# A change to a kernel

A Trainium2 kernel in raw Bass. Each change is traced through the code before it is run; then its result is given, and at the end why.

## The inputs

From the reference program:

~~~python
kernel_name = 'mk_decoder_preln_d1_seqx_r8_06e241'
~~~

The reference program's inputs, by name, type and shape:

~~~text
x: float32 [32, 64, 256]
ctx_1024: float32 [32, 64, 128]
L0_attn_Wq: float32 [256, 2048]
L0_attn_Wk: float32 [256, 2048]
L0_attn_Wv: float32 [256, 2048]
L0_attn_Ww: float32 [256, 2048]
L0_attn_cq: float32 [2048, 4]
L0_attn_ck: float32 [2048, 4]
L0_attn_cv: float32 [2048, 4]
L0_attn_Wf1: float32 [256, 128]
L0_attn_Wf2: float32 [128, 2048]
L0_attn_Wb: float32 [256, 16]
L0_attn_Wg1: float32 [256, 128]
L0_attn_Wg2: float32 [128, 2048]
L0_attn_bg2: float32 [2048]
L0_attn_norm_w: float32 [128]
L0_attn_Wo: float32 [2048, 256]
L0_xattn_Wq: float32 [256, 2048]
L0_xattn_Wk: float32 [128, 2048]
L0_xattn_Wv: float32 [128, 2048]
L0_xattn_Wo: float32 [2048, 256]
L0_xattn_gq: float32 [128]
L0_xattn_gk: float32 [128]
L0_ffn_gate_w: float32 [8, 256]
L0_ffn_expert_w: float32 [8, 256, 256]
L0_ffn_expert_b: float32 [8, 256]
~~~

## The kernel

This version passes the check below. Parts that the changes do not touch are left out, as marked.

~~~python
from contextlib import ExitStack, contextmanager
import numpy as np
import concourse.bass as bass
from concourse import mybir
F32 = mybir.dt.float32
BF16 = mybir.dt.bfloat16
ALU = mybir.AluOpType
ACT = mybir.ActivationFunctionType
AX = mybir.AxisListType
P = 128
B, T, HID = 32, 64, 256
TOKENS = B * T
CDIM = 128
H = 16
KH = HID // P
PAIRS = TOKENS // P
G = 512
NP = G // P
NS = G // T
GROUPS = TOKENS // G
UNITS = GROUPS * H
TAPS = 4
E = 8
# ... lines 24 to 26 left out
SCALE = float(P) ** -0.5
FAR = float(np.exp(70.0))
HALVES = [T >> n for n in range(1, 7)]
LEVELS = len(HALVES) + 1
W_Q, W_K, W_V, W_W = (n * KH * P for n in range(4))
W_F2 = 4 * KH * P
W_G2 = W_F2 + P
# ... lines 34 to 41 stand in the diff
    mid = T // 2
    after = same & (s % T >= mid) & (s <= t)
    before = same & (s % T < mid) & (s > t)
    span = after.astype(np.float32) - before.astype(np.float32)
    causal = (same & (s <= t)).astype(np.float32)
    earlier = np.tril(np.ones((E, E), np.float32), -1).reshape(1, E * E).repeat(P, axis=0)
    return np.concatenate([np.eye(P, dtype=np.float32), span, causal, earlier], axis=1)
# ... lines 49 to 56 left out
    tables.append(np.concatenate([np.zeros((P, P), bool), np.eye(P, dtype=bool)], axis=1))
    return np.stack(tables).astype(np.float32)
@contextmanager
def stage_semaphores(nc):
    with ExitStack() as ctx:
        used = []
        def sem(name):
            used.append(ctx.enter_context(nc.semaphore(name)))
            return used[-1]
        yield sem
        with nc.Block() as block:
            @block.sync
# ... lines 69 to 75 stand in the diff
        def sem(name):
            return sems(f"{tag}_{name}")
        stats = sb("stats", [P, PAIRS, 6])
        moments = sb("moments", [P, PAIRS, 2])
        eps = sb("eps", [P, 1])
# ... lines 81 to 84 left out
        loaded = sem("loaded")
# ... lines 86 to 92 left out
        kept = sem("kept")
        block = ctx.enter_context(nc.Block())
        @block.sync
        def _(sp):
# ... lines 97 to 102 stand in the diff
            if load is not None:
                dve.wait_ge(loaded, 16 * len(load))
            for p in range(PAIRS):
                dve.bn_stats(stats[:, p, :], x_all[:, p, :]).then_inc(stats_done, 1)
# ... lines 107 to 122 left out
        def _(act):
            act.wait_ge(eps_set, 1)
            act.wait_ge(moments_done, 1)
            act.activation(std[:], moments[:, :, 1], ACT.Sqrt, bias=eps[:]).then_inc(std_done, 1)
# ... lines 127 to 132 left out
        def _(pe):
# ... lines 134 to 142 left out
def lowrank_block(nc, sems, xT_all, f1T, g1T, beta, Wf1g1, Wb, ident, small):
    with ExitStack() as ctx:
        def sb(name, shape, dt=F32):
            return ctx.enter_context(nc.sbuf_tensor(name, shape, dt))
        def sem(name):
            return sems(name)
# ... lines 149 to 156 left out
        block = ctx.enter_context(nc.Block())
        @block.tensor
        def _(pe):
# ... lines 160 to 177 left out
        def _(act):
            for g in range(GROUPS):
                cols = slice(g * G, (g + 1) * G)
                act.wait_ge(low_done, g + 1)
                act.activation(bT[:, cols], banks[2][0:H, :], ACT.Sigmoid).then_inc(bT_kept, 1)
                act.copy(f1T[:, cols], banks[0][:]).then_inc(low_kept, 1)
        @block.vector
        def _(dve):
            for g in range(GROUPS):
                dve.wait_ge(low_done, g + 1)
                dve.tensor_copy(g1T[:, g * G:(g + 1) * G], banks[1][:]).then_inc(low_kept, 1)
            dve.wait_ge(beta_turned, 1)
            dve.tensor_copy(beta.rearrange("p g h q -> p g q h"),
                            beta_ps[:].rearrange("p (g q) h -> p g q h", g=GROUPS)).then_inc(beta_done, 1)
def gsa_block(nc, sems, w_heads, x_all, xT_all, f1T, g1T, beta, Wo, consts, far_flag):
    ident, span, causal = consts
    with ExitStack() as ctx:
        def sb(name, shape, dt=F32):
            return ctx.enter_context(nc.sbuf_tensor(name, shape, dt))
        def psum(name, shape, dt=F32):
            return ctx.enter_context(nc.psum_tensor(name, shape, dt))
        def sem(name):
            return sems(name)
        hw = [sb(f"head_weights{i}", [P, W_HEAD]) for i in range(2)]
# ... lines 202 to 212 left out
        v_tok = [sb(f"v_tok{i}", [P, G]) for i in range(2)]
        qk = sb("qk", [P, G])
        score = sb("score", [P, G])
# ... lines 216 to 221 left out
        o_chan = sb("o_chan", [P, G])
        ones = sb("ones", [P, P])
        half = sb("half", [P, 1])
# ... lines 225 to 235 left out
        smax = sb("smax", [P, NP])
        nmax = sb("nmax", [P, NP])
        Z = sb("Z", [P, NP])
        Zeps = [sb(f"Zeps{i}", [P, NP]) for i in range(2)]
        ssq = sb("ssq", [P, NP])
# ... lines 241 to 243 left out
        bank0, bank1, bank2, bank3, bank4, bank5 = (psum(f"bank{n}", [P, G]) for n in range(6))
        outacc = [psum(f"outacc{n}", [P, 2, HID]) for n in range(2)]
# ... lines 246 to 253 left out
        S = {n: sem(n) for names in primed.values() for n in names.split()}
        weights_in = [sem(f"weights_in{i}") for i in range(2)]
        consts_set = sem("consts_set")
# ... lines 257 to 260 left out
        block = ctx.enter_context(nc.Block())
        CONV = TAPS - 1
        def prime(eng, who):
            for n in primed[who].split():
                eng.sem_inc(S[n], 1)
        def done(n, times=1):
            return times * (n + 1) + 1
        def before(n, times=1):
            return times * n + 1
        def two_before(n):
            return n
        def run_units(eng, front, merged, group_start=None, group_end=None):
# ... lines 273 to 284 left out
        def pc(t, p):
            return t[:, p * P:(p + 1) * P]
        @block.sync
        def _(sp):
            def load(n, h, par):
                sp.dma_start(hw[par][:], w_heads[h]).then_inc(weights_in[par], 16)
# ... lines 291 to 311 left out
            def front(n, par):
                pool.wait_ge(S["gx"], before(n))
                pool.tensor_copy(f1[:], f1T[:, bass.ts(n // H, G)]).then_inc(S["f1_s"], 1)
                pool.wait_ge(weights_in[par], 16 * (n // 2 + 1))
                pool.wait_ge(S["gate_th"], before(n))
                pool.tensor_tensor(hbias[:], hw[par][:, W_BIAS:W_BIAS + 1], half[:], ALU.mult)\
                    .then_inc(S["hbias_s"], 1)
# ... lines 319 to 342 left out
            def f_q(n, par):
                pe.wait_ge(weights_in[par], 16 * (n // 2 + 1))
                pe.wait_ge(S["convv"], before(n, CONV))
                project(n, par, bank0, W_Q, "xq")
            def f_k(n, par):
                pe.wait_ge(S["convw"], before(n, CONV))
                project(n, par, bank1, W_K, "xk")
            def f_v(n, par):
                pe.wait_ge(S["convq"], done(n, CONV))
                project(n, par, bank0, W_V, "xv")
# ... lines 353 to 601 left out
            def front(n, par):
                f_convq(n, par)
                f_convk(n, par)
                f_convv(n, par)
                f_glog(n, par)
                f_convw(n, par)
                f_convq(n + 1, 1 - par)
# ... lines 609 to 637 left out
                dve.tensor_tensor(score[:], bank2[:], expD[:], ALU.mult).then_inc(S["score_s"], 1)
                dve.wait_ge(S["score_s"], done(a))
                dve.tensor_reduce(smax[:], pairs(score), AX.X, ALU.max).then_inc(S["smax_s"], 1)
# ... lines 641 to 687 left out
def gsa_general_block(nc, sems, w_heads, tables_dram, x_all, x_view, xT_all, f1T, g1T, beta, Wo, consts, far_flag,
                      always=False):
    ident, _, _ = consts
# ... lines 691 to 698 left out
    start, at = {}, 0
# ... lines 700 to 703 left out
    def through(i, section, step, level=0):
# ... lines 705 to 707 left out
    with ExitStack() as ctx:
        def sb(name, shape, dt=F32):
            return ctx.enter_context(nc.sbuf_tensor(f"n_{name}", shape, dt))
        def psum(name, shape, dt=F32):
            return ctx.enter_context(nc.psum_tensor(f"n_{name}", shape, dt))
        def sem(name):
            return sems(f"n_{name}")
        hw = sb("head_weights", [P, W_HEAD])
# ... lines 716 to 721 left out
        ones = sb("ones", [P, P])
        half, l2eps, hbias = (sb(n, [P, 1]) for n in ("half", "l2eps", "hbias"))
        zeros = sb("zeros", [P, G], BF16)
        lnw, rw, coef, smax, nmax, Z, Zeps, ssq, y, lny, rho = (
            sb(n, [P, NP]) for n in "lnw rw coef smax nmax Z Zeps ssq y lny rho".split())
        bank = [psum(f"bank{n}", [P, G]) for n in range(6)]
        outacc = [psum(f"outacc{n}", [P, 2, HID]) for n in range(2)]
        turn = sem("turn")
# ... lines 730 to 732 left out
        consts_set = sem("consts_set")
        group_out = sem("group_out")
        block = ctx.enter_context(nc.Block())
        def pc(t, p):
            return t[:, p * P:(p + 1) * P]
        def pairs(t):
            return t[:].rearrange("p (q c) -> p q c", q=NP)
        def when_far(eng, units, first=None):
# ... lines 741 to 761 left out
            def first():
                pool.sem_inc(turn, 1)
                pool.memset(ones[:], 1.0).then_inc(consts_set, 1)
                pool.memset(half[:], 0.5).then_inc(consts_set, 1)
                pool.memset(l2eps[:], L2EPS).then_inc(consts_set, 1)
                pool.memset(zeros[:], 0.0).then_inc(consts_set, 1)
                pool.wait_ge(consts_set, 4)
# ... lines 769 to 849 left out
        def _(act):
            def units():
                act.wait_ge(consts_set, 4)
                with act.Fori(0, UNITS) as i:
# ... lines 854 to 877 left out
                    for p in range(NP):
                        last = act.activation(pc(probs, p), pc(score, p), ACT.Exp, bias=nmax[:, p:p + 1],
                                              scale=SCALE, accum_out=Z[:, p:p + 1])
# ... lines 881 to 896 left out
        def _(dve):
            def first():
                dve.sem_inc(group_out, 1)
                dve.wait_ge(x_back, 16)
# ... lines 901 to 909 left out
            def unit(i):
# ... lines 911 to 928 left out
                with dve.Fori(0, LEVELS) as level:
# ... lines 930 to 934 left out
                    dve.wait_ge(turn, ahead(i, "scores", "decayed", level))
                    dve.tensor_tensor(part[:], bank[2][:], decay[:], ALU.mult).then_inc(turn, 1)
                    dve.wait_ge(turn, ahead(i, "scores", "summed", level))
                    dve.tensor_tensor(score[:], score[:], part[:], ALU.add).then_inc(turn, 1)
                dve.wait_ge(turn, ahead(i, "softmax", "smax"))
                dve.tensor_reduce(smax[:], pairs(score), AX.X, ALU.max).then_inc(turn, 1)
                dve.wait_ge(turn, ahead(i, "softmax", "nmax"))
                dve.tensor_scalar(nmax[:], smax[:], -SCALE, None, ALU.mult).then_inc(turn, 1)
                dve.wait_ge(turn, ahead(i, "softmax", "Zeps"))
# ... lines 944 to 957 left out
                for p in range(NP):
                    last = dve.tensor_scalar(pc(o_tok, p), pc(bank[4], p), rho[:, p:p + 1], None, ALU.mult)
                last.then_inc(turn, 1)
                dve.wait_ge(turn, ahead(i, "outputs", "o_chan"))
# ... lines 962 to 996 stand in the diff
                act.wait_ge(turned, g + 1)
# ... lines 998 to 1006 stand in the diff
        def psum(name, shape, dt=F32):
            return ctx.enter_context(nc.psum_tensor(f"x_{name}", shape, dt))
# ... lines 1009 to 1047 stand in the diff
            for n in primed[who].split():
                eng.sem_inc(S[n], 1)
        def done(n, times=1):
# ... lines 1051 to 1064 stand in the diff
            return t[:, p * P:(p + 1) * P]
        def over(t, n):
            return t.unsqueeze(2).broadcast_to([P, NP, n])
        @block.sync
        def _(sp):
            def load(n, h, par):
# ... lines 1071 to 1274 stand in the diff
        def sb(name, shape, dt=F32):
            return ctx.enter_context(nc.sbuf_tensor(f"e_{name}", shape, dt))
        def psum(name, shape, dt=F32):
            return ctx.enter_context(nc.psum_tensor(f"e_{name}", shape, dt))
        def sem(name):
            return sems(f"e_{name}")
        xg = [sb(f"xg{i}", [P, KH, G]) for i in range(2)]
# ... lines 1282 to 1289 left out
        Z = sb("Z", [P, NP])
# ... lines 1291 to 1296 left out
        bias = [psum(f"bias{i}", [P, 2, HID]) for i in range(2)]
        primed = {
            "tensor": "logit gatesT_x bias_x y_x",
            "scalar": "exps gatesT_s",
            "vector": "logits_s above_s ties_s tied_s beats_s rank_s top_s shifted_s chosen_s Z_s rZ_s gates_s "
                      "biased y_s",
# ... lines 1303 to 1309 stand in the diff
        def prime(eng, who):
            for n in primed[who].split():
                eng.sem_inc(S[n], 1)
        def done(n, times=1):
            return times * (n + 1) + 1
        def before(n, times=1):
            return times * n + 1
        def over(t, n):
# ... lines 1318 to 1325 stand in the diff
                    .then_inc(stored, 16)
            sp.wait_ge(stored, 16 * GROUPS)
        @block.gpsimd
        def _(pool):
            prime(pool, "gpsimd")
            with pool.Fori(0, GROUPS // 2) as m:
                for par in range(2):
                    g = 2 * m + par
                    pool.wait_ge(S["y_x"], before(g, YS))
                    pool.tensor_copy(xg[par][:], xT_all[:, :, bass.ts(g, G)]).then_inc(S["xg_s"], 1)
# ... lines 1336 to 1342 stand in the diff
                    pe.wait_ge(S["xg_s"], done(g))
                    pe.wait_ge(S["logits_s"], before(g))
                    for p in range(NP):
                        for k in range(KH):
                            last = pe.matmul(small[:, p, :], xg[par][:, k, p * P:(p + 1) * P], gate_w[:, k, :],
                                             start=(k == 0), stop=(k == KH - 1))
# ... lines 1349 to 1372 left out
        def _(act):
            prime(act, "scalar")
            with act.Fori(0, GROUPS) as g:
                act.wait_ge(S["shifted_s"], done(g))
                act.wait_ge(S["chosen_s"], before(g))
                act.activation(ex[:], shifted[:], ACT.Exp).then_inc(S["exps"], 1)
                act.wait_ge(S["gatesT_x"], done(g))
                act.wait_ge(S["bias_x"], before(g))
                act.copy(gatesT[:], gT[:]).then_inc(S["gatesT_s"], 1)
# ... lines 1382 to 1388 stand in the diff
            with dve.Fori(0, GROUPS) as g:
                dve.wait_ge(S["logit"], done(g))
                dve.wait_ge(S["shifted_s"], before(g))
                dve.tensor_copy(logits[:], small[:]).then_inc(S["logits_s"], 1)
# ... lines 1393 to 1401 left out
                dve.tensor_reduce(rank[:], above[:], AX.X, ALU.add).then_inc(S["rank_s"], 1)
                dve.tensor_reduce(top[:], logits[:], AX.X, ALU.max).then_inc(S["top_s"], 1)
                dve.wait_ge(S["top_s"], done(g))
                dve.wait_ge(S["exps"], before(g))
                dve.tensor_tensor(shifted[:], logits[:], over(top[:], E), ALU.subtract).then_inc(S["shifted_s"], 1)
                dve.wait_ge(S["exps"], done(g))
# ... lines 1408 to 1411 left out
                dve.tensor_reduce(Z[:], chosen[:], AX.X, ALU.add).then_inc(S["Z_s"], 1)
                dve.wait_ge(S["Z_s"], done(g))
                dve.reciprocal(rZ[:], Z[:]).then_inc(S["rZ_s"], 1)
                dve.wait_ge(S["rZ_s"], done(g))
# ... lines 1416 to 1436 left out
def decoder_layer(nc, ins, outs):
    with ExitStack() as ctx:
        def sb(name, shape, dt=F32):
            return ctx.enter_context(nc.sbuf_tensor(name, shape, dt))
        x_all = sb("x_all", [P, PAIRS, HID])
        cst = sb("cst", [P, 3 * P + E * E])
        lower = cst[:, 3 * P:3 * P + E * E]
        ident, span, causal = cst[:, 0:P], cst[:, P:2 * P], cst[:, 2 * P:3 * P]
        far_flag = sb("far_flag", [1, 1], mybir.dt.int32)
        x_view = ins["x"].rearrange("b t c -> (b t) c").rearrange("(q p) c -> p q c", p=P)
        o_view = outs[0].rearrange("b t c -> (b t) c").rearrange("(q p) c -> p q c", p=P)
        with ExitStack() as stage:
            sems = stage.enter_context(stage_semaphores(nc))
            def st(name, shape, dt=F32):
                return stage.enter_context(nc.sbuf_tensor(name, shape, dt))
            xT_all = st("xT_all", [P, KH, TOKENS + G])
# ... lines 1453 to 1457 left out
            Wo = st("Wo", [P, H * HID])
            norm_w = st("norm_w", [P, 1])
            layernorm_block(nc, sems, "ln1", x_all, xT_all, ident, load=[
                (cst[:], ins["consts"]), (x_all[:], x_view), (Wf1g1[:], ins["Wf1g1"]), (Wb[:], ins["Wb"]),
                (norm_w[:], ins["norm_w"]), (Wo[:], ins["Wo"])])
            lowrank_block(nc, sems, xT_all, f1T, g1T, beta[:, 0:GROUPS], Wf1g1, Wb, ident, None)
            wo_scaled = sems("wo_scaled")
            with nc.Block() as block:
                @block.vector
                def _(dve):
                    dve.tensor_scalar(Wo[:], Wo[:], norm_w[:], None, ALU.mult).then_inc(wo_scaled, 1)
                @block.gpsimd
                def _(pool):
                    pool.memset(xT_all[:, :, TOKENS:TOKENS + G], 0.0).then_inc(wo_scaled, 1)
                    pool.memset(f1T[:, TOKENS:TOKENS + G], 0.0).then_inc(wo_scaled, 1)
                    pool.memset(g1T[:, TOKENS:TOKENS + G], 0.0).then_inc(wo_scaled, 1)
                    pool.memset(beta[:, GROUPS:GROUPS + 1], 0.0).then_inc(wo_scaled, 1)
            gsa_block(nc, sems, ins["w_heads"], x_all, xT_all, f1T, g1T, beta[:], Wo, (ident, span, causal),
                      far_flag)
            with stage_semaphores(nc) as general_sems:
                gsa_general_block(nc, general_sems, ins["w_heads"], ins["tables"], x_all, x_view, xT_all, f1T, g1T,
                                  beta[:], Wo, (ident, span, causal), far_flag)
        with ExitStack() as stage:
            sems = stage.enter_context(stage_semaphores(nc))
            def st(name, shape, dt=F32):
                return stage.enter_context(nc.sbuf_tensor(name, shape, dt))
# ... lines 1484 to 1508 stand in the diff
        rows = w.shape[0]
        return w.reshape(rows // P, P, H, P).transpose(2, 1, 0, 3).reshape(H, P, -1)
    conv = np.stack([a[f"L0_attn_c{n}"].reshape(H, P, TAPS) for n in "qkv"] +
                    [a["L0_attn_cv"].reshape(H, P, TAPS)], axis=2).reshape(H, P, 4 * TAPS)
    w_heads = np.concatenate(
        [by_head(a[f"L0_attn_W{n}"]) for n in "qkvw"] + [by_head(a["L0_attn_Wf2"]), by_head(a["L0_attn_Wg2"]),
         conv, a["L0_attn_bg2"].reshape(H, P, 1)], axis=2)
    f1g1 = np.stack([a["L0_attn_Wf1"].reshape(KH, P, P), a["L0_attn_Wg1"].reshape(KH, P, P)], axis=2)
    return {
        "x": a["x"],
        "consts": shape_constants(),
        "tables": level_tables(),
        "w_heads": w_heads,
        "Wf1g1": f1g1.transpose(1, 0, 2, 3),
# ... lines 1523 to 1529 stand in the diff
        "experts": a["L0_ffn_expert_w"].reshape(E, KH, P, HID).transpose(2, 1, 0, 3),
        "expert_b": a["L0_ffn_expert_b"],
        "Wo": a["L0_attn_Wo"].reshape(H, P, HID).transpose(1, 0, 2).reshape(P, H * HID),
# ... lines 1533 to 1546 left out
~~~

## The check

Each version is built for the chip and then run in the instruction-level simulator with its race detector on. The run must end, and the outputs must be finite and agree with the reference within bounds. A version can fail by a data race, a semaphore race, a deadlock, NaN or inf, wrong values, a read of memory that it has not written, or a refusal by the build. The simulator fills memory that was never written with NaN and refuses most reads of bytes that still belong to an earlier tile. The race detector takes semaphore waits and drains, with what follows from them, as order. Queue order serves between TensorE's matmuls and transposes, except in the row-tile case below; on another engine it does not order a compute instruction's write after an earlier compute instruction's read, whatever the distance. It also counts as data races, when nothing orders them, two engines on one PSUM bank and 32-partition quadrant, reads included; two matmuls from different row tiles of one tiling mode into one bank and quadrant; and two Pool instructions in which different Q7 cores both read or both write the same 16 partitions, the cores being counted from each operand's start partition. A wait on an engine's compute instruction covers its earlier compute instructions. Most reads of SBUF or PSUM bytes last written under another tensor's name are refused, padding included.

## Change 1, to the kernel above

~~~diff
--- before.py
+++ after.py
@@ -34,8 +34,8 @@
 W_CONV = W_G2 + P
 W_BIAS = W_CONV + 4 * TAPS
 W_HEAD = W_BIAS + 1
-X_Q, X_K, X_V = 0, KH * P, KH * P + P
-X_HEAD = KH * P + 2 * P
+X_Q, X_K = 0, KH * P
+X_HEAD = KH * P + P
 def shape_constants():
     s, t = np.meshgrid(np.arange(P), np.arange(P), indexing="ij")
     same = (s // T) == (t // T)
@@ -69,7 +69,7 @@
             def _(sp):
                 for s in used:
                     sp.sem_clear(s)
-def layernorm_block(nc, sems, tag, x_all, xT_all, ident, load=None):
+def layernorm_block(nc, sems, tag, x_all, xT_all, ident, load=None, prefetch=(), prefetched=None):
     with ExitStack() as ctx:
         def sb(name, shape, dt=F32):
             return ctx.enter_context(nc.sbuf_tensor(f"{tag}_{name}", shape, dt))
@@ -97,6 +97,8 @@
             if load is not None:
                 for dst, src in load:
                     sp.dma_start(dst, src).then_inc(loaded, 16)
+            for dst, src in prefetch:
+                sp.dma_start(dst, src).then_inc(prefetched, 16)
         @block.vector
         def _(dve):
             dve.memset(eps[:], EPS).then_inc(eps_set, 1)
@@ -962,35 +964,40 @@
                 dve.scalar_tensor_tensor(out=o_chan[:], in0=gate[:], scalar=1.0, in1=bank[5][:], op0=ALU.add,
                                          op1=ALU.mult).then_inc(turn, 1)
             when_far(dve, units, first)
-def context_block(nc, sems, ctx_all, ctxT, gqk, xT_pad, ident, load):
+def context_block(nc, sems, ctx_all, ctxT, gq_gk, gqk, WvT, Wo, xT_pad, ident, loaded, loaded_count):
     with ExitStack() as ctx:
         def sem(name):
             return sems(name)
         banks = [ctx.enter_context(nc.psum_tensor(f"ctx_turned{k}", [P, G], F32)) for k in range(2)]
-        gq_gk = ctx.enter_context(nc.sbuf_tensor("gq_gk", [P, 2], F32))
-        loaded = sem("ctx_loaded")
+        WvWo = [ctx.enter_context(nc.psum_tensor(f"WvWo{k}", [P, 2, HID], F32)) for k in range(2)]
         turned = sem("ctx_turned")
         kept = sem("ctx_kept")
         gqk_done = sem("gqk_done")
         padded = sem("ctx_padded")
+        product = sem("WvWo_product")
+        product_kept = sem("WvWo_kept")
         block = ctx.enter_context(nc.Block())
-        @block.sync
-        def _(sp):
-            for dst, src in load:
-                sp.dma_start(gq_gk[:] if dst is None else dst, src).then_inc(loaded, 16)
         @block.gpsimd
         def _(pool):
             pool.memset(ctxT[:, TOKENS:TOKENS + G], 0.0).then_inc(padded, 1)
             pool.memset(xT_pad, 0.0).then_inc(padded, 1)
         @block.tensor
         def _(pe):
-            pe.wait_ge(loaded, 16 * len(load))
+            pe.wait_ge(loaded, loaded_count)
             for g in range(GROUPS):
                 if g >= 2:
                     pe.wait_ge(kept, g - 1)
                 for p in range(NP):
                     last = pe.transpose(banks[g % 2][:, p * P:(p + 1) * P], ctx_all[:, g * NP + p, :], ident)
                 last.then_inc(turned, 1)
+            for m in range(H // 2):
+                if m >= 2:
+                    pe.wait_ge(product_kept, m - 1)
+                for n in range(2):
+                    h = 2 * m + n
+                    last = pe.matmul(WvWo[m % 2][:, n, :], WvT[:, h, :], Wo[:, h * HID:(h + 1) * HID],
+                                     start=True, stop=True)
+                last.then_inc(product, 1)
         @block.scalar
         def _(act):
             for g in range(GROUPS):
@@ -998,9 +1005,13 @@
                 act.copy(ctxT[:, g * G:(g + 1) * G], banks[g % 2][:]).then_inc(kept, 1)
         @block.vector
         def _(dve):
-            dve.wait_ge(loaded, 16 * len(load))
+            dve.wait_ge(loaded, loaded_count)
             dve.tensor_tensor(gqk[:], gq_gk[:, 0:1], gq_gk[:, 1:2], ALU.mult).then_inc(gqk_done, 1)
-def cross_block(nc, sems, w_heads, x_all, xT_all, ctxT, gqk, Wo, ident):
+            for m in range(H // 2):
+                dve.wait_ge(product, m + 1)
+                dve.tensor_copy(Wo[:, 2 * m * HID:(2 * m + 2) * HID], WvWo[m % 2][:].rearrange("p a c -> p (a c)"))\
+                    .then_inc(product_kept, 1)
+def cross_block(nc, sems, w_heads, x_all, xT_all, ctx_all, ctxT, gqk, WvWo, ident):
     with ExitStack() as ctx:
         def sb(name, shape, dt=F32):
             return ctx.enter_context(nc.sbuf_tensor(f"x_{name}", shape, dt))
@@ -1009,39 +1020,39 @@
         def sem(name):
             return sems(f"x_{name}")
         hw = [sb(f"head_weights{i}", [P, X_HEAD]) for i in range(2)]
-        ctxg = sb("ctxg", [P, G])
+        xg = sb("xg", [P, KH, G])
+        ctxTg = sb("ctxTg", [P, G])
+        ctxg = sb("ctxg", [P, NP, CDIM])
+        squares = sb("squares", [P, G])
+        k_tok = sb("k_tok", [P, G])
+        q_tok = sb("q_tok", [P, G])
+        k = sb("k_chan", [P, G])
         q = sb("q_chan", [P, G])
-        q2 = sb("q2", [P, G])
-        ksq = sb("ksq", [P, G])
-        k_tok = sb("k_tok", [P, G])
-        k = sb("k_chan", [P, G])
-        v_tok = sb("v_tok", [P, G])
         score = sb("score", [P, NP, T])
         probs = sb("probs", [P, NP, T])
         wide = sb("wide", [P, NP, P])
         wide_chan = sb("wide_chan", [P, G])
-        o_chan = sb("o_chan", [P, G])
-        ones = sb("ones", [P, 1])
+        pc_chan = sb("pc_chan", [P, G])
         eps = sb("eps", [P, 1])
         zeros = sb("zeros", [P, G], BF16)
-        ssk = sb("ssk", [P, NP])
-        ln2 = sb("ln2", [P, 2, NP])
-        rk_rq = sb("rk_rq", [P, 2, NP])
-        rq = sb("rq", [P, NP])
+        ssk, lnk, rk = sb("ssk", [P, NP]), sb("lnk", [P, NP]), sb("rk", [P, NP])
+        ssq, lnq, rq = sb("ssq", [P, NP]), sb("lnq", [P, NP]), sb("rq", [P, NP])
         smax = sb("smax", [P, NP])
         Z = sb("Z", [P, NP])
         rZ = sb("rZ", [P, NP])
-        bank0, bank1, bank2, bank3, bank4, bank5 = (psum(f"bank{n}", [P, G]) for n in range(6))
+        k_raw, q_raw, kT, qT, scores_ps, out_ps = (
+            psum(n, [P, G]) for n in ("k_raw", "q_raw", "kT", "qT", "scores_ps", "out_ps"))
         outacc = [psum(f"outacc{n}", [P, 2, HID]) for n in range(2)]
         primed = {
-            "tensor": "xq xk xv qss kT scores probsT o wo",
-            "scalar": "q_s q2_s ksq_s lnk lnq rkq exps wide_chan_s o_chan_s v_s k_s",
-            "vector": "score_s smax_s sub_s Z_s rZ_s wide_s k_tok_s rq_s",
-            "gpsimd": "ctxg_s",
+            "tensor": "k_x q_x turned_x scores_x probsT_x pc_x wo_x",
+            "scalar": "ssk_s lnk_s rk_s ssq_s lnq_s rq_s k_s exps wide_chan_s pc_chan_s",
+            "vector": "q_s k_tok_s q_tok_s smax_s sub_s Z_s rZ_s wide_s",
         }
         S = {n: sem(n) for names in primed.values() for n in names.split()}
         weights_in = [sem(f"weights_in{i}") for i in range(2)]
         consts_set = sem("consts_set")
+        group_in = sem("group_in")
+        group_ctx_in = sem("group_ctx_in")
         group_out = sem("group_out")
         block = ctx.enter_context(nc.Block())
         def prime(eng, who):
@@ -1051,14 +1062,15 @@
             return times * (n + 1) + 1
         def before(n, times=1):
             return times * n + 1
-        def run_units(eng, front, merged, group_start=None, group_end=None):
-            front(0, 0)
+        def run_units(eng, first, second, merged, group_start=None, group_end=None):
+            first()
+            second()
             with eng.Fori(0, GROUPS) as g:
                 if group_start is not None:
                     group_start(g)
-                with eng.Fori(0, H // 2) as j:
+                with eng.Fori(0, H // 2) as i:
                     for par in range(2):
-                        merged(g * H + j * 2 + par, j * 2 + par, par)
+                        merged(g * H + i * 2 + par, i * 2 + par, par)
                 if group_end is not None:
                     group_end(g)
         def pc(t, p):
@@ -1071,204 +1083,203 @@
                 sp.dma_start(hw[par][:], w_heads[h]).then_inc(weights_in[par], 16)
             load(0, 0, 0)
             load(1, 1, 1)
-            with sp.Fori(0, UNITS // 2 - 1) as m:
+            with sp.Fori(0, UNITS // 2) as m:
                 for par in range(2):
                     n = 2 * m + par
-                    sp.wait_ge(S["xv"], done(n))
+                    sp.wait_ge(S["q_x"], done(n))
                     load(n + 2, (n + 2) % H, par)
-            sp.wait_ge(S["xv"], done(UNITS - 2))
-            load(UNITS, 0, 0)
         @block.gpsimd
         def _(pool):
-            prime(pool, "gpsimd")
-            pool.memset(ones[:], 1.0).then_inc(consts_set, 1)
             pool.memset(eps[:], EPS).then_inc(consts_set, 1)
             pool.memset(zeros[:], 0.0).then_inc(consts_set, 1)
             pool.memset(wide[:], 0.0).then_inc(consts_set, 1)
-            def front(n, par):
-                pool.wait_ge(S["xv"], before(n))
-                pool.tensor_copy(ctxg[:], ctxT[:, bass.ts(n // H, G)]).then_inc(S["ctxg_s"], 1)
-            def merged(i, h, par):
-                front(i + 1, 1 - par)
-            run_units(pool, front, merged)
+            with pool.Fori(0, GROUPS) as g:
+                pool.wait_ge(S["k_x"], before(g * H))
+                pool.tensor_copy(ctxTg[:], ctxT[:, bass.ts(g, G)]).then_inc(group_in, 1)
+                pool.wait_ge(S["q_x"], before(g * H))
+                pool.tensor_copy(xg[:], xT_all[:, :, bass.ts(g, G)]).then_inc(group_in, 1)
+                pool.wait_ge(S["pc_x"], before(g * H))
+                pool.tensor_copy(ctxg[:], ctx_all[:, bass.ts(g, NP), :]).then_inc(group_ctx_in, 1)
+            pool.wait_ge(S["k_x"], before(UNITS))
+            pool.tensor_copy(ctxTg[:], ctxT[:, TOKENS:TOKENS + G]).then_inc(group_in, 1)
+            pool.wait_ge(S["q_x"], before(UNITS))
+            pool.tensor_copy(xg[:], xT_all[:, :, TOKENS:TOKENS + G]).then_inc(group_in, 1)
         @block.tensor
         def _(pe):
             prime(pe, "tensor")
-            pe.wait_ge(consts_set, 4)
-            def f_q(n, par):
+            pe.wait_ge(consts_set, 3)
+            def project_k(n, par):
                 pe.wait_ge(weights_in[par], 16 * (n // 2 + 1))
-                pe.wait_ge(S["lnq"], before(n))
-                for kk in range(KH):
-                    last = pe.matmul(bank0[:], hw[par][:, X_Q + kk * P:X_Q + (kk + 1) * P],
-                                     xT_all[:, kk, bass.ts(n // H, G)], start=(kk == 0), stop=(kk == KH - 1))
-                last.then_inc(S["xq"], 1)
-            def f_k(n, par):
-                pe.wait_ge(S["ctxg_s"], done(n))
+                pe.wait_ge(group_in, 2 * (n // H + 1))
                 pe.wait_ge(S["k_tok_s"], before(n))
                 for p in range(NP):
-                    last = pe.matmul(pc(bank1, p), pc(ctxg, p), hw[par][:, X_K:X_K + P], start=True, stop=True)
-                last.then_inc(S["xk"], 1)
-            def f_v(n, par):
-                pe.wait_ge(S["v_s"], before(n))
-                for p in range(NP):
-                    last = pe.matmul(pc(bank4, p), pc(ctxg, p), hw[par][:, X_V:X_V + P], start=True, stop=True)
-                last.then_inc(S["xv"], 1)
-            def f_qss(n, par):
-                pe.wait_ge(S["q2_s"], done(n))
-                pe.wait_ge(S["q_s"], done(n))
-                for p in range(NP):
-                    last = pe.matmul(bank0[:, p:p + 1], pc(q2, p), ones[:], start=True, stop=True)
-                last.then_inc(S["qss"], 1)
-            def f_kT(n, par):
-                pe.wait_ge(S["k_tok_s"], done(n))
-                pe.wait_ge(S["k_s"], before(n))
-                for p in range(NP):
-                    last = pe.transpose(pc(bank3, p), pc(k_tok, p), ident)
-                last.then_inc(S["kT"], 1)
-            def front(n, par):
-                f_q(n, par)
-                f_k(n, par)
-                f_v(n, par)
-                f_qss(n, par)
-                f_kT(n, par)
-            def merged(i, h, par):
-                n, npar = i + 1, 1 - par
-                pe.wait_ge(S["k_s"], done(i))
-                pe.wait_ge(S["q_s"], done(i))
-                pe.wait_ge(S["o_chan_s"], before(i))
+                    last = pe.matmul(pc(k_raw, p), pc(ctxTg, p), hw[par][:, X_K:X_K + P], start=True, stop=True)
+                last.then_inc(S["k_x"], 1)
+            def project_q(n, par):
+                pe.wait_ge(S["q_tok_s"], before(n))
+                for p in range(NP):
+                    for kk in range(KH):
+                        last = pe.matmul(pc(q_raw, p), xg[:, kk, p * P:(p + 1) * P],
+                                         hw[par][:, X_Q + kk * P:X_Q + (kk + 1) * P],
+                                         start=(kk == 0), stop=(kk == KH - 1))
+                last.then_inc(S["q_x"], 1)
+            def turn(m):
+                pe.wait_ge(S["k_tok_s"], done(m))
+                pe.wait_ge(S["k_s"], before(m))
+                for p in range(NP):
+                    pe.transpose(pc(kT, p), pc(k_tok, p), ident)
+                pe.wait_ge(S["q_tok_s"], done(m))
+                pe.wait_ge(S["q_s"], before(m))
+                for p in range(NP):
+                    last = pe.transpose(pc(qT, p), pc(q_tok, p), ident)
+                last.then_inc(S["turned_x"], 1)
+            def scores(m):
+                pe.wait_ge(S["k_s"], done(m))
+                pe.wait_ge(S["q_s"], done(m))
+                pe.wait_ge(S["sub_s"], before(m))
                 for p in range(NP):
                     for half in range(2):
                         at = slice(p * P + half * T, p * P + (half + 1) * T)
-                        last = pe.matmul(bank2[half * T:(half + 1) * T, p * T:(p + 1) * T], q[:, at], k[:, at],
+                        last = pe.matmul(scores_ps[half * T:(half + 1) * T, p * T:(p + 1) * T], q[:, at], k[:, at],
                                          start=True, stop=True)
-                last.then_inc(S["scores"], 1)
-                f_q(n, npar)
-                f_k(n, npar)
-                pe.wait_ge(S["wide_s"], done(i, 2))
-                pe.wait_ge(S["wide_chan_s"], before(i))
-                for p in range(NP):
-                    last = pe.transpose(pc(bank5, p), wide[:, p, :], ident)
-                last.then_inc(S["probsT"], 1)
-                f_v(n, npar)
-                f_qss(n, npar)
-                pe.wait_ge(S["wide_chan_s"], done(i))
-                for p in range(NP):
-                    last = pe.matmul(pc(bank2, p), pc(v_tok, p), pc(wide_chan, p), start=True, stop=True)
-                last.then_inc(S["o"], 1)
-                f_kT(n, npar)
-                pe.wait_ge(S["o_chan_s"], done(i))
-                for p in range(NP):
-                    last = pe.matmul(outacc[p // 2][:, p % 2, :], pc(o_chan, p), Wo[:, bass.ts(h, HID)],
+                last.then_inc(S["scores_x"], 1)
+            def merged(j, h, par):
+                turn(j + 1)
+                project_k(j + 2, par)
+                pe.wait_ge(S["wide_s"], done(j, 2))
+                pe.wait_ge(S["pc_chan_s"], before(j))
+                for p in range(NP):
+                    last = pe.transpose(pc(out_ps, p), wide[:, p, :], ident)
+                last.then_inc(S["probsT_x"], 1)
+                project_q(j + 2, par)
+                pe.wait_ge(group_ctx_in, j // H + 1)
+                pe.wait_ge(S["wide_chan_s"], done(j))
+                for p in range(NP):
+                    last = pe.matmul(pc(out_ps, p), ctxg[:, p, :], pc(wide_chan, p), start=True, stop=True)
+                last.then_inc(S["pc_x"], 1)
+                scores(j + 1)
+                pe.wait_ge(S["pc_chan_s"], done(j))
+                for p in range(NP):
+                    last = pe.matmul(outacc[p // 2][:, p % 2, :], pc(pc_chan, p), WvWo[:, bass.ts(h, HID)],
                                      start=False, stop=False, skip_group_check=True)
-                last.then_inc(S["wo"], 1)
+                last.then_inc(S["wo_x"], 1)
+            def first():
+                project_k(0, 0)
+                project_q(0, 0)
+            def second():
+                turn(0)
+                project_k(1, 1)
+                project_q(1, 1)
+                scores(0)
             def group_start(g):
                 pe.wait_ge(group_out, g + 1)
                 for n in range(2):
                     pe.matmul(outacc[n][:].rearrange("p a c -> p (a c)"), zeros[:, 0:P], zeros[:],
                               start=True, stop=False, skip_group_check=True)
-            run_units(pe, front, merged, group_start=group_start)
+            run_units(pe, first, second, merged, group_start=group_start)
         @block.scalar
         def _(act):
             act.preload_act_table_set("natural_log_exp_and_others")
             prime(act, "scalar")
-            act.wait_ge(consts_set, 4)
-            def f_q(n, par):
-                act.wait_ge(S["xq"], done(n))
-                act.wait_ge(S["scores"], before(n))
-                act.copy(q[:], bank0[:]).then_inc(S["q_s"], 1)
-                act.wait_ge(S["qss"], before(n))
-                act.activation(q2[:], bank0[:], ACT.Square).then_inc(S["q2_s"], 1)
-            def f_ksq(n, par):
-                act.wait_ge(S["xk"], done(n))
-                act.wait_ge(S["lnk"], before(n))
-                for p in range(NP):
-                    act.activation(pc(ksq, p), pc(bank1, p), ACT.Square, accum_out=ssk[:, p:p + 1])\
-                        .then_inc(S["ksq_s"], 1)
-            def f_norms(n, par):
-                act.wait_ge(S["ksq_s"], done(n, NP))
-                act.wait_ge(S["rkq"], before(n))
-                act.activation(ln2[:, 0, :], ssk[:], ACT.Ln, bias=eps[:], scale=1.0 / P).then_inc(S["lnk"], 1)
-                act.wait_ge(S["qss"], done(n))
-                act.activation(ln2[:, 1, :], bank0[:, 0:NP], ACT.Ln, bias=eps[:], scale=1.0 / P)\
-                    .then_inc(S["lnq"], 1)
-                act.wait_ge(S["lnk"], done(n))
-                act.wait_ge(S["lnq"], done(n))
-                act.wait_ge(S["k_tok_s"], before(n))
-                act.wait_ge(S["rq_s"], before(n))
-                act.activation(rk_rq[:], ln2[:], ACT.Exp, scale=-0.5).then_inc(S["rkq"], 1)
-            def f_v(n, par):
-                act.wait_ge(S["xv"], done(n))
-                act.wait_ge(S["o"], before(n))
-                act.copy(v_tok[:], bank4[:]).then_inc(S["v_s"], 1)
-            def f_k(n, par):
-                act.wait_ge(S["kT"], done(n))
-                act.wait_ge(S["scores"], before(n))
-                act.activation(k[:], bank3[:], ACT.Copy, scale=gqk[:]).then_inc(S["k_s"], 1)
-            def front(n, par):
-                f_q(n, par)
-                f_ksq(n, par)
-                f_norms(n, par)
-                f_v(n, par)
-                f_k(n, par)
-            def merged(i, h, par):
-                n, npar = i + 1, 1 - par
-                act.wait_ge(S["sub_s"], done(i))
-                act.wait_ge(S["wide_s"], before(i, 2))
+            act.wait_ge(consts_set, 3)
+            def rms(n, raw, raw_step, ss, ln, r, ss_step, ln_step, r_step, scaled_step):
+                act.wait_ge(S[ln_step], before(n))
+                act.wait_ge(S[raw_step], done(n))
+                for p in range(NP):
+                    act.activation(pc(squares, p), pc(raw, p), ACT.Square, accum_out=ss[:, p:p + 1])\
+                        .then_inc(S[ss_step], 1)
+                act.wait_ge(S[ss_step], done(n, NP))
+                act.wait_ge(S[r_step], before(n))
+                act.activation(ln[:], ss[:], ACT.Ln, bias=eps[:], scale=1.0 / P).then_inc(S[ln_step], 1)
+                act.wait_ge(S[ln_step], done(n))
+                act.wait_ge(S[scaled_step], before(n))
+                act.activation(r[:], ln[:], ACT.Exp, scale=-0.5).then_inc(S[r_step], 1)
+            def rms_k(n):
+                rms(n, k_raw, "k_x", ssk, lnk, rk, "ssk_s", "lnk_s", "rk_s", "k_tok_s")
+            def rms_q(n):
+                rms(n, q_raw, "q_x", ssq, lnq, rq, "ssq_s", "lnq_s", "rq_s", "q_tok_s")
+            def keep_k(m):
+                act.wait_ge(S["turned_x"], done(m))
+                act.wait_ge(S["scores_x"], before(m))
+                act.activation(k[:], kT[:], ACT.Copy, scale=gqk[:]).then_inc(S["k_s"], 1)
+            def exps(m):
+                act.wait_ge(S["sub_s"], done(m))
+                act.wait_ge(S["wide_s"], before(m, 2))
                 act.activation(probs[:], score[:], ACT.Exp, scale=SCALE).then_inc(S["exps"], 1)
-                f_q(n, npar)
-                f_ksq(n, npar)
-                act.wait_ge(S["probsT"], done(i))
-                act.wait_ge(S["o"], before(i))
-                act.copy(wide_chan[:], bank5[:]).then_inc(S["wide_chan_s"], 1)
-                f_norms(n, npar)
-                act.wait_ge(S["o"], done(i))
-                act.wait_ge(S["wo"], before(i))
-                act.copy(o_chan[:], bank2[:]).then_inc(S["o_chan_s"], 1)
-                f_v(n, npar)
-                f_k(n, npar)
-            run_units(act, front, merged)
+            def first():
+                rms_k(0)
+                rms_q(0)
+            def second():
+                keep_k(0)
+                rms_k(1)
+                rms_q(1)
+                exps(0)
+            def merged(j, h, par):
+                keep_k(j + 1)
+                rms_k(j + 2)
+                act.wait_ge(S["probsT_x"], done(j))
+                act.wait_ge(S["pc_x"], before(j))
+                act.copy(wide_chan[:], out_ps[:]).then_inc(S["wide_chan_s"], 1)
+                rms_q(j + 2)
+                act.wait_ge(S["pc_x"], done(j))
+                act.wait_ge(S["wo_x"], before(j))
+                act.copy(pc_chan[:], out_ps[:]).then_inc(S["pc_chan_s"], 1)
+                exps(j + 1)
+            run_units(act, first, second, merged)
         @block.vector
         def _(dve):
             prime(dve, "vector")
             dve.sem_inc(group_out, 1)
-            dve.wait_ge(consts_set, 4)
-            def front(n, par):
-                dve.wait_ge(S["rkq"], done(n))
-                dve.wait_ge(S["score_s"], before(n))
-                dve.tensor_copy(rq[:], rk_rq[:, 1, :]).then_inc(S["rq_s"], 1)
-                dve.wait_ge(S["kT"], before(n))
-                for p in range(NP):
-                    last = dve.tensor_scalar(pc(k_tok, p), pc(bank1, p), rk_rq[:, 0, p:p + 1], None, ALU.mult)
+            dve.wait_ge(consts_set, 3)
+            def normalise(n):
+                dve.wait_ge(S["rk_s"], done(n))
+                dve.wait_ge(S["turned_x"], before(n))
+                for p in range(NP):
+                    last = dve.tensor_scalar(pc(k_tok, p), pc(k_raw, p), rk[:, p:p + 1], None, ALU.mult)
                 last.then_inc(S["k_tok_s"], 1)
-            def merged(i, h, par):
-                s3 = bank2[:, 0:NP * T].rearrange("p (q t) -> p q t", q=NP)
-                dve.wait_ge(S["scores"], done(i))
-                dve.wait_ge(S["rq_s"], done(i))
-                dve.wait_ge(S["exps"], before(i))
-                dve.tensor_tensor(score[:], s3, over(rq[:], T), ALU.mult).then_inc(S["score_s"], 1)
-                dve.wait_ge(S["score_s"], done(i))
-                dve.tensor_reduce(smax[:], score[:], AX.X, ALU.max).then_inc(S["smax_s"], 1)
-                dve.wait_ge(S["smax_s"], done(i))
-                dve.tensor_tensor(score[:], score[:], over(smax[:], T), ALU.subtract).then_inc(S["sub_s"], 1)
-                dve.wait_ge(S["exps"], done(i))
+                dve.wait_ge(S["rq_s"], done(n))
+                for p in range(NP):
+                    last = dve.tensor_scalar(pc(q_tok, p), pc(q_raw, p), rq[:, p:p + 1], None, ALU.mult)
+                last.then_inc(S["q_tok_s"], 1)
+            def keep_q(m):
+                dve.wait_ge(S["turned_x"], done(m))
+                dve.wait_ge(S["scores_x"], before(m))
+                dve.tensor_copy(q[:], qT[:]).then_inc(S["q_s"], 1)
+            def softmax(m):
+                s3 = scores_ps[:, 0:NP * T].rearrange("p (q t) -> p q t", q=NP)
+                dve.wait_ge(S["scores_x"], done(m))
+                dve.tensor_reduce(smax[:], s3, AX.X, ALU.max).then_inc(S["smax_s"], 1)
+                dve.wait_ge(S["smax_s"], done(m))
+                dve.wait_ge(S["exps"], before(m))
+                dve.tensor_tensor(score[:], s3, over(smax[:], T), ALU.subtract).then_inc(S["sub_s"], 1)
+                dve.wait_ge(S["exps"], done(m))
                 dve.tensor_reduce(Z[:], probs[:], AX.X, ALU.add).then_inc(S["Z_s"], 1)
-                dve.wait_ge(S["Z_s"], done(i))
+                dve.wait_ge(S["Z_s"], done(m))
                 dve.reciprocal(rZ[:], Z[:]).then_inc(S["rZ_s"], 1)
-                dve.wait_ge(S["rZ_s"], done(i))
-                dve.wait_ge(S["probsT"], before(i))
+                dve.wait_ge(S["rZ_s"], done(m))
+                dve.wait_ge(S["probsT_x"], before(m))
                 for half in range(2):
                     rows = slice(half * T, (half + 1) * T)
                     dve.tensor_tensor(wide[rows, :, half * T:(half + 1) * T], probs[rows, :, :],
                                       over(rZ[:], T)[rows], ALU.mult).then_inc(S["wide_s"], 1)
-                front(i + 1, 1 - par)
+            def first():
+                normalise(0)
+            def second():
+                keep_q(0)
+                normalise(1)
+                softmax(0)
+            def merged(j, h, par):
+                keep_q(j + 1)
+                normalise(j + 2)
+                softmax(j + 1)
             def group_end(g):
-                dve.wait_ge(S["wo"], before(g * H + H))
+                dve.wait_ge(S["wo_x"], before(g * H + H))
                 for m in range(2):
                     xs = x_all[:, bass.ds(g * NP + 2 * m, 2), :]
                     last = dve.tensor_tensor(xs, xs, outacc[m][:], ALU.add)
                 last.then_inc(group_out, 1)
-            run_units(dve, front, merged, group_end=group_end)
-def experts_block(nc, sems, x_all, xT_all, gate_w, experts, expert_b, lower, ident, load, out_view):
+            run_units(dve, first, second, merged, group_end=group_end)
+def experts_block(nc, sems, x_all, xT_all, gate_w, experts, expert_b, lower, ident, loaded, loaded_count, out_view):
     EP = E // 2
     RING = 4
     with ExitStack() as ctx:
@@ -1303,7 +1314,6 @@
             "gpsimd": "xg_s",
         }
         S = {n: sem(n) for names in primed.values() for n in names.split()}
-        loaded = sem("loaded")
         stored = sem("stored")
         block = ctx.enter_context(nc.Block())
         YS = NP * EP
@@ -1318,8 +1328,6 @@
             return t.unsqueeze(2).broadcast_to([P, NP, n])
         @block.sync
         def _(sp):
-            for dst, src in load:
-                sp.dma_start(dst, src).then_inc(loaded, 16)
             with sp.Fori(0, GROUPS) as g:
                 sp.wait_ge(S["y_s"], done(g, 2 * YS))
                 sp.dma_start(out_view[:, bass.ds(g * NP, NP), :], x_all[:, bass.ds(g * NP, NP), :])\
@@ -1336,7 +1344,7 @@
         @block.tensor
         def _(pe):
             prime(pe, "tensor")
-            pe.wait_ge(loaded, 16 * len(load))
+            pe.wait_ge(loaded, loaded_count)
             with pe.Fori(0, GROUPS // 2) as m:
                 for par in range(2):
                     g = 2 * m + par
@@ -1382,7 +1390,7 @@
         @block.vector
         def _(dve):
             prime(dve, "vector")
-            dve.wait_ge(loaded, 16 * len(load))
+            dve.wait_ge(loaded, loaded_count)
             theirs = logits[:].unsqueeze(2).broadcast_to([P, NP, E, E])
             own = logits[:].unsqueeze(3).broadcast_to([P, NP, E, E])
             earlier = lower.rearrange("p (a b) -> p a b", a=E).unsqueeze(1).broadcast_to([P, NP, E, E])
@@ -1484,25 +1492,25 @@
             xT_all = st("xT2_all", [P, KH, TOKENS + G])
             ctxT = st("ctxT", [P, TOKENS + G])
             ctx_all = st("ctx_all", [P, PAIRS, CDIM])
+            gq_gk = st("gq_gk", [P, 2])
             gqk = st("gqk", [P, 1])
             xWo = st("xWo", [P, H * HID])
-            c_view = ins["ctx"].rearrange("b t c -> (b t) c").rearrange("(q p) c -> p q c", p=P)
-            layernorm_block(nc, sems, "ln2", x_all, xT_all, ident)
-            context_block(nc, sems, ctx_all, ctxT, gqk, xT_all[:, :, TOKENS:TOKENS + G], ident,
-                          [(ctx_all[:], c_view), (None, ins["gq_gk"]), (xWo[:], ins["xWo"])])
-            cross_block(nc, sems, ins["x_heads"], x_all, xT_all, ctxT, gqk, xWo, ident)
-        with ExitStack() as stage:
-            sems = stage.enter_context(stage_semaphores(nc))
-            def st(name, shape, dt=F32):
-                return stage.enter_context(nc.sbuf_tensor(name, shape, dt))
-            xT_all = st("xT3_all", [P, KH, TOKENS])
+            WvT = st("WvT", [P, H, CDIM])
             gate_w = st("gate_w", [P, KH, E])
             experts = st("experts", [P, KH, E, HID])
             expert_b = st("expert_b", [E, HID])
-            layernorm_block(nc, sems, "ln3", x_all, xT_all, ident)
-            experts_block(nc, sems, x_all, xT_all, gate_w, experts, expert_b, lower, ident,
-                          [(gate_w[:], ins["gate_w"]), (experts[:], ins["experts"]), (expert_b[:], ins["expert_b"])],
-                          o_view)
+            c_view = ins["ctx"].rearrange("b t c -> (b t) c").rearrange("(q p) c -> p q c", p=P)
+            context_in, experts_in = sems("context_in"), sems("experts_in")
+            from_dram = [(ctx_all[:], c_view), (gq_gk[:], ins["gq_gk"]), (WvT[:], ins["xWvT"]),
+                         (xWo[:], ins["xWo"])]
+            layernorm_block(nc, sems, "ln2", x_all, xT_all, ident, prefetch=from_dram, prefetched=context_in)
+            context_block(nc, sems, ctx_all, ctxT, gq_gk, gqk, WvT, xWo, xT_all[:, :, TOKENS:TOKENS + G], ident,
+                          context_in, 16 * len(from_dram))
+            cross_block(nc, sems, ins["x_heads"], x_all, xT_all, ctx_all, ctxT, gqk, xWo, ident)
+            from_dram = [(gate_w[:], ins["gate_w"]), (experts[:], ins["experts"]), (expert_b[:], ins["expert_b"])]
+            layernorm_block(nc, sems, "ln3", x_all, xT_all, ident, prefetch=from_dram, prefetched=experts_in)
+            experts_block(nc, sems, x_all, xT_all, gate_w, experts, expert_b, lower, ident, experts_in,
+                          16 * len(from_dram), o_view)
 def layout(inputs):
     a = {n: np.ascontiguousarray(v) for n, v in inputs.items()}
     def by_head(w):
@@ -1523,7 +1531,8 @@
         "Wb": a["L0_attn_Wb"].reshape(KH, P, H).transpose(1, 0, 2),
         "norm_w": a["L0_attn_norm_w"].reshape(P, 1),
         "ctx": a["ctx_1024"],
-        "x_heads": np.concatenate([by_head(a[f"L0_xattn_W{n}"]) for n in "qkv"], axis=2),
+        "x_heads": np.concatenate([by_head(a[f"L0_xattn_W{n}"]) for n in "qk"], axis=2),
+        "xWvT": a["L0_xattn_Wv"].reshape(CDIM, H, P).transpose(2, 1, 0),
         "gq_gk": np.stack([a["L0_xattn_gq"], a["L0_xattn_gk"]], axis=1),
         "xWo": a["L0_xattn_Wo"].reshape(H, P, HID).transpose(1, 0, 2).reshape(P, H * HID),
         "gate_w": a["L0_ffn_gate_w"].T.reshape(KH, P, E).transpose(1, 0, 2),
~~~

### Trace

1. Hunks in order.
 - Constants: `X_HEAD` drops to `KH * P + P` = 384.
 - `layernorm_block`: `prefetch` DMAs on SP, counted on `prefetched`.
 - `context_block`: own loads removed; `WvWo` products written over `Wo`; semaphores `product`, `product_kept`; two more PSUM banks.
 - `cross_block`: new buffers (`xg`, `ctxTg`, `ctxg`, `q_tok`, `squares`), renamed banks, two-unit lookahead, semaphores `group_in`, `group_ctx_in`.
 - `experts_block`: takes `loaded`, `loaded_count`.
 - `decoder_layer`: the ln2, cross, ln3 and experts stages share one stage.
 - `layout`: `x_heads` holds q and k; `xWvT` added.

2. Prefetch. Four DMAs add 64 to `context_in`; PE and DVE wait `16 * len(from_dram)` = 64, the full total, so no partial completion passes. Pool reads `ctx_all` only in the next block, after PE and DVE have passed that wait. Experts: three DMAs, wait 48, on both engines shown. Destinations are allocated before ln2 and ln3 and nothing else writes them meanwhile.

3. `WvWo` product. `xWvT` is [d, h, c]; `WvT[:, h, :]` as lhsT with `Wo` [d, HID] gives [c, HID], which is Wv_h Wo_h. Does the second `start=True` in one bank spoil the first half? The Trainium skill's PSUM page says `first_mm` clears bits and not data, and neither half accumulates later, so no. Reuse: m=2 waits `product_kept` 1 (m=0 read out); m=7 waits 6. In-place overwrite: DVE writes pair m after `product` m+1, whose matmuls have finished reading that pair, while PE reads another pair.

4. Weights. SP loads n+2 after `q_x` done(n); `project_k(n)` precedes `project_q(n)` on PE, so both readers are finished. UNITS = 64: n reaches 63, loading 64 and 65. `project_k(65, 1)` waits 16·33 = 528; parity 1 gets 1 + 32 loads. Parity 0 for unit 64 also has 33. The previous load of a parity is fully awaited before the next is issued, so no mixed count.

5. Group inputs. Pool increments `group_in` twice per group; unit 16 waits 4. `ctxTg` for group 1 waits `k_x` ≥ 17, counting the prime, so unit 15 has been projected; `xg` waits `q_x` ≥ 17. `project_q(15)` precedes `project_k(16)` on PE: no cycle. Could Pool be stuck on `ctxg`? For group 1 that copy waits for `pc_x` of unit 15 and sits after both input copies, while the group 2 copies are wanted only at unit 32, so it clears. Units 64 and 65 wait 10; Pool supplies 8 + 2 from the zeroed pads, written in the context block. `group_ctx_in` is needed only up to 4.

6. Start and order. PE: project 0, `turn(0)`, project 1, `scores(0)`. ACT: both rms of 0, `keep_k(0)`, both rms of 1, `exps(0)`. DVE: `normalise(0)`, `keep_q(0)`, `normalise(1)`, `softmax(0)`. Each wait points at an earlier item on the other queues. For merged j: `scores(j+1)` follows `pc` on PE, `softmax(j+1)` follows `normalise(j+2)`, and that needs `rq` of j+2, whose `project_q` is issued before PE waits on `wide_chan_s`. `exps(j+1)` comes after `pc_chan` on ACT, and PE issues scores before waiting for `pc_chan_s` done(j). No cycle. At a group's end DVE waits `wo_x` for unit 16g+15; PE reaches that wo without needing `group_out`, and only then waits for it.

7. PSUM banks.
 - `k_raw`, `q_raw`: ACT squares, then DVE scales after `rk_s`/`rq_s`, then PE rewrites after `k_tok_s`/`q_tok_s`.
 - `kT`: `k_s`; `qT`: `q_s`; `scores_ps`: both DVE reads precede `sub_s`, which the next scores awaits.
 - `out_ps` is used twice per unit: the transposes wait `pc_chan_s` before(j), ACT copies after `probsT_x`, the matmuls wait `wide_chan_s` done(j), ACT copies after `pc_x`.
 Banks total eight here and four in context.

8. Same-engine reuse, where queue order is no help.
 - `squares`: written for k and q, but each rms waits for its own `ss_step` done(n, NP) before proceeding.
 - `ss`: awaits the previous ln; `ln` the previous r; `r` the previous scaling.
 - `smax`(m): overwritten after `scores_x` done(m), which PE issued after `sub_s` of m−1.
 - `rZ`(m): `exps` of m awaited `wide_s` ≥ 2m+1, and DVE awaits that exps. `Z`: its reader is awaited through `rZ_s`.
 - `probs`: the wait on `wide_s` also covers the earlier Z reduction. `wide`: awaits `probsT_x` before(m).
 - `k_tok` and `q_tok`: one wait on `turned_x` covers both transposes.

9. Removed waits: the Pool prime and the `ones` memset. `consts_set` now gets three increments and all waits are 3. Every name in `primed` is primed by its owner.

10. Algebra. `q_raw` and `k_raw` are token-major; q is scaled per token by `rq`, k by `rk`, then `gqk` multiplies k after transposing. `ctxg` as lhsT with the transposed probabilities gives [c, t]; times `WvWo`, [t, HID]. The zero tail gives Ln(eps), finite. Reassociation stays in fp32.

11. Legality and space. The subtraction has one PSUM input; the `wide` inputs share start quadrants; Pool touches SBUF only. Stage buffers with `x_all` and `cst` come to about 97 KiB per partition; cross adds about 31 KiB. The experts block's own buffers are partly left out, so that total cannot be formed, but over 100 KiB remains. The expert reads of `xT_all` stay within TOKENS, rewritten by ln3.

12. Weighing: no fault found. The riskiest new access is the double use of `out_ps`, closed by `pe.wait_ge(S["wide_chan_s"], done(j))` and `pe.wait_ge(S["pc_chan_s"], before(j))`. The remaining doubt is space in the experts block and other unprinted lines. The forecast is a pass.

Verdict before the run: it passes the check (chance of passing: 87 in 100).

### Result

The version passed the check.

## Why change 1 passed

A near version failed with a data race:

~~~text
PsumBankConflict: PSUM bank conflict (core 0): Activation READ(x_q_raw) and the earlier PE WRITE(x_q_raw) both use PSUM bank 1, partitions 0-31, and nothing orders them: the earlier instruction is PE instruction #4695 and engine Activation is only synchronized with PE instructions through #4689.
Prior Instruction I-2743 :  PE Matmult out=[dt.float32@x_q_raw_set+384:[[512, 128], [1, 128]]] in=[dt.float32@x_head_weights0_set+128:[[384, 128], [1, 128]], dt.float32@x_xg_set+896:[[1024, 128], [1, 128]]] start_tensor_calc=False stop_tensor_calc=True tile_size=(128, 128) tile_position=(0, 0)  update:S[x_q_x]++1
[cut]
~~~

From that version to this one (the hunks that bear on the fault; 3 others are left out):

~~~diff
--- before.py
+++ after.py
@@ -1123,5 +1123,5 @@
                                          hw[par][:, X_Q + kk * P:X_Q + (kk + 1) * P],
                                          start=(kk == 0), stop=(kk == KH - 1))
-                    last.then_inc(S["q_x"], 1)
+                last.then_inc(S["q_x"], 1)
             def turn(m):
                 pe.wait_ge(S["k_tok_s"], done(m))
@@ -1183,8 +1183,8 @@
             prime(act, "scalar")
             act.wait_ge(consts_set, 3)
-            def rms(n, raw, raw_step, raw_times, ss, ln, r, ss_step, ln_step, r_step, scaled_step):
+            def rms(n, raw, raw_step, ss, ln, r, ss_step, ln_step, r_step, scaled_step):
                 act.wait_ge(S[ln_step], before(n))
-                for p in range(NP):
-                    act.wait_ge(S[raw_step], before(n, raw_times) + (p + 1 if raw_times > 1 else 1))
+                act.wait_ge(S[raw_step], done(n))
+                for p in range(NP):
                     act.activation(pc(squares, p), pc(raw, p), ACT.Square, accum_out=ss[:, p:p + 1])\
                         .then_inc(S[ss_step], 1)
@@ -1196,7 +1196,7 @@
                 act.activation(r[:], ln[:], ACT.Exp, scale=-0.5).then_inc(S[r_step], 1)
             def rms_k(n):
-                rms(n, k_raw, "k_x", 1, ssk, lnk, rk, "ssk_s", "lnk_s", "rk_s", "k_tok_s")
+                rms(n, k_raw, "k_x", ssk, lnk, rk, "ssk_s", "lnk_s", "rk_s", "k_tok_s")
             def rms_q(n):
-                rms(n, q_raw, "q_x", NP, ssq, lnq, rq, "ssq_s", "lnq_s", "rq_s", "q_tok_s")
+                rms(n, q_raw, "q_x", ssq, lnq, rq, "ssq_s", "lnq_s", "rq_s", "q_tok_s")
             def keep_k(m):
                 act.wait_ge(S["turned_x"], done(m))
~~~

The version holds at `k_raw` and `q_raw` because each unit's writes on TensorE are closed by one increment after the last matmul, and every other engine waits for that count, directly or through ACT's `rk_s` and `rq_s`, before touching the bank. The delicate place is `q_raw`: PE writes it in `NP` blocks of two matmuls, and ACT then squares it block by block. Here `last.then_inc(S["q_x"], 1)` stands outside the `p` loop and `rms` does `act.wait_ge(S[raw_step], done(n))` before its first `Square`, so ACT starts only after all of PE's writes of that unit.

The near version incremented `q_x` inside the loop and let ACT read block p after p + 1 increments. The columns were disjoint, but all blocks lie in PSUM bank 1. The message pairs an Activation read of `x_q_raw` with the PE matmul writing `x_q_raw_set+384`, the last block, with ACT synchronized only through PE #4689 while the write is #4695: six instructions, three blocks of two matmuls. That places the read likely at the first block.

The deciding rule, in the stated check and the PSUM page, is that two engines may not be unordered on one bank and 32-partition quadrant, whatever the columns.

On a chip. No chip run of this version is shown, and a pass in the simulator leaves that open.

The trace in hindsight. The forecast was right. Step 7 decided it, though its `q_raw` line, "ACT squares, then DVE scales", names the order without quoting `act.wait_ge(S[raw_step], done(n))` or the single increment after the loop, which is the risk the near version exposes. Step 12 picked `out_ps` as the riskiest access instead; that one does close by the lines it quotes.

Recounted: 64 and 48 for the prefetches, 33 loads and 528 per parity, 10 on `group_in`, 17 for unit 16, eight PSUM banks in the cross block and four in the context block, which are not held together. Step 11 rested on left-out expert buffers; the run settles that space doubt.

To carry over. When a TensorE result is consumed by another engine in column blocks, check that the wait covers every matmul into that PSUM bank and quadrant, since disjoint columns do not separate the accesses.
